# A change to a kernel

A Trainium2 kernel in raw Bass. Each change is traced through the code before it is run; then its result is given, and at the end why.

## The inputs

From the reference program:

~~~python
kernel_name = 'mk_xattn_ffn_d1_seqx_r2_272f84'
~~~

The reference program's inputs, by name, type and shape:

~~~text
x: float32 [2, 1024, 2048]
ctx_4096: float32 [2, 2048, 2048]
L0_xattn_x1_scale: float32 [1]
L0_xattn_x1_zp: float32 [1]
L0_xattn_x2_scale: float32 [1]
L0_xattn_x2_zp: float32 [1]
L0_ffn_W_base: float32 [2048, 2048]
L0_ffn_b_base: float32 [2048]
L0_ffn_W_router: float32 [8, 2048]
L0_ffn_lora_A: float32 [8, 16, 2048]
L0_ffn_lora_B: float32 [8, 2048, 16]
~~~

## The kernel

This version passes the check below. Parts that the changes do not touch are left out, as marked.

~~~python
# ... lines 1 to 6 stand in the diff
    F16 = mybir.dt.float16
    BF16 = mybir.dt.bfloat16
    U8 = mybir.dt.uint8
    U16 = mybir.dt.uint16
    I32 = mybir.dt.int32
# ... lines 12 to 18 stand in the diff
    HF = 1024
    CH = 512
    NPAIR = 8
    NI = 2 * NPAIR
# ... lines 23 to 25 left out
    KB = 1024
    ctx = ExitStack()
    with ctx:
        sem = lambda n: ctx.enter_context(nc.semaphore(n))
# ... lines 30 to 35 stand in the diff
        CS = [at(f"CS{i}", [128, HF], F32, R1 + i * 4 * KB) for i in range(4)]
        XU = [at(f"XU{i}", [128, D], U8, R1 + (16 + 2 * i) * KB) for i in range(2)]
        XV = [at(f"XV{i}", [128, KT // 2, 128, 2], U8, R1 + (20 + 2 * i) * KB) for i in range(2)]
        XR = at("XR", [128, 2, 10, HF], F32, R1 + 24 * KB)
        CU = [at(f"CU{i}", [128, HF], U8, R5 + 8 * KB + i * KB) for i in range(4)]
# ... lines 41 to 46 stand in the diff
        S0R, S1R, R2A, R2B, S4R = R0, R0 + 16 * KB, R2, R2 + 16 * KB, R4
        RB = [R1 + i * 16 * KB for i in range(4)]
        FB = {B11: fb("FB11", S0R), "B12": fb("FB12", RB[0]), B21: fb("FB21", RB[1]), B22: fb("FB22", S1R),
              T3: fb("FT3", RB[0]), T2: fb("FT2", RB[2]), T1: fb("FT1", S4R), T4: fb("FT4", RB[1])}
        WJ = at("WJ", [128, 8, 4, 128], F16, RB[3])
        HOME = {B11: RB[3], B21: S0R, T2: R2B, T1: RB[2], B22: S4R, T3: S1R, T4: RB[0]}
        HOME1 = {B11: R2B, T3: S1R, T2: RB[2], B21: S4R, B22: RB[0], T1: S0R, T4: RB[3]}
        WS = [[at(f"WS{h}{k}", [128, 8, 4, 2, 2, 64], F16, home[k]) for k in range(7)] for h, home in enumerate((HOME, HOME1))]
        FX1 = {B11: fb("FX11", R2A), B22: fb("FX22", RB[3]), B21: fb("FX21", S0R)}
        FY1 = [at(f"FY{p}", [128, 4, 4, 128], F32, (R4 + 24 * KB, R5)[p]) for p in range(2)]
        ARW = at("ARW", [128, 48, 136], F16, R2A)
# ... lines 58 to 68 stand in the diff
            n = mybir.dt.size(dt)
            for v in shape[1:]:
# ... lines 71 to 79 left out
        LN_AT = top[0]
        LN = small("LN", [128, NT, 8], F32)
        ON = small("ON", [128, 128], BF16)
        CT = small("CT", [128, 8, 2], F32)
        ST1 = small("ST1", [128, 2, 4, 6], F32)
        MV = small("MV", [128, NT, 2], F32)
        L2 = small("L2", [128, 4, NT], F32)
        JK = small("JK", [128, 1], F32)
        IO = small("IO", [128, 8], F32)
        IOI = small("IOI", [128, 8], I32)
        FS = small("FS", [128, 20], F32)
        FM = small("FM", [128, 20], F32)
        FX = small("FX", [128, 1], F32)
        FR = small("FR", [128, 32], F32)
# ... lines 94 to 98 left out
        RT = small("RT", [128, 2, 64], F32)
        HW = small("HW", [128, 2, 2, 128], F16)
# ... lines 101 to 106 stand in the diff
        z1, z2, s1, s2 = S4[:, 1:2], S4[:, 3:4], S4[:, 0:1], S4[:, 2:3]
        s_cst = sem("s_cst")
        s_k = sem("s_k")
        s_pk = sem("s_pk")
        s_dv = sem("s_dv")
# ... lines 112 to 120 left out
        s_u8 = sem("s_u8")
# ... lines 122 to 128 left out
        s_sp = [[sem(f"s_sp{h}_{t}") for t in range(NT)] for h in range(2)]
        s_br = sem("s_br")
        s_hd = sem("s_hd")
        s_bd = sem("s_bd")
# ... lines 133 to 138 stand in the diff
        s_al = sem("s_al")
        s_aw = sem("s_aw")
        s_ar = sem("s_ar")
        s_b2 = sem("s_b2")
# ... lines 143 to 148 stand in the diff
        s_wh = sem("s_wh")
        s_wl = sem("s_wl")
# ... lines 151 to 157 left out
        s_ss = sem("s_ss")
        s_hi = sem("s_hi")
        s_lo = sem("s_lo")
        s_xt = [sem(f"s_xt{i}") for i in range(7)]
        s_pe = sem("s_pe")
# ... lines 163 to 167 left out
        s_ex = sem("s_ex")
        s_mx = sem("s_mx")
# ... lines 170 to 176 stand in the diff
        x_slot = lambda t: SLOT_OF[t]
        again = lambda t: t >= 8 and SLOT_OF[t] < 8
# ... lines 179 to 181 left out
        def slots_free(eng, h, *slots):
            tiles = [max(t for t in range(NT) if SLOT_OF[t] == s) for s in slots]
            eng.wait_ge(s_b2, max(grp(t // 8, h, t % 8) for t in tiles) + 1)
            for t in tiles:
                eng.wait_ge(s_sp[h][t], 16)
        def plan(*lines):
            steps = []
            for word in " ".join(lines).split():
                kind = word.rstrip("0123456789-")
                a, _, z = word[len(kind):].partition("-")
                steps += [(kind, i) for i in range(int(a), int(z or a) + 1)]
# ... lines 193 to 207 stand in the diff
        def ctx_quantised(eng, u):
            eng.wait_ge(s_cp, C_P.index(u) + 1)
        def ctx_centred(eng, u):
            if u in K_V:
                eng.wait_ge(s_kv, K_V.index(u) + 1)
            else:
                eng.wait_ge(s_ks, K_S.index(u) + 1)
        def x_centred(eng, t, part=1):
            s, v = (s_vv, V_V) if t in V_V else (s_vs, V_S)
            eng.wait_ge(s, v.index(t) + 1 + (part if 0 in v else 0))
        def centre_x(eng, t, op, s):
            if t >= 8:
                eng.wait_ge(s_mm, grp(0, 1, t - 8) + 1)
# ... lines 221 to 236 left out
        A11, A12, A22, S1, S3, S2, S4C = range(7)
        PROD = [("P1", A11, B11, "X"), ("P2", A12, B21, "Z"), ("P6", S2, T2, "X"), ("P5", S1, T1, "X"),
# ... lines 239 to 245 left out
        PI = {q: n for n, q in enumerate(q for q in range(NI) if q != NPAIR)}
# ... lines 247 to 268 left out
        SLOT = {(0, j): j for j in range(7)}
        for i in range(1, NI):
            for j in range(7):
                SLOT[i, j] = SLOT[i - 1, j if i == NPAIR else freed(i - 1, j)[1]]
        XT_USE = {(i, j): sum(SLOT[q, m] == SLOT[i, j] for q in range(i) if q != NPAIR for m in range(7)) + 1
                  for i in range(NI) if i != NPAIR for j in range(7)}
        for j in range(7):
# ... lines 276 to 291 stand in the diff
        part_of = lambda h, blk, p, x: WS[h][blk][:, 4 * p:4 * p + 4, :, x, :, :].rearrange("p j k a b -> p (j k) (a b)")
        hi_of = lambda h, blk, p: part_of(h, blk, p, 0)
        lo_of = lambda h, blk, p: part_of(h, blk, p, 1)
        low1 = lambda blk, p: 14 + 2 * SPLIT1.index(blk) + p + 1
        sum1 = lambda blk: 4 + SUMS1.index(blk) + 1
        block = ctx.enter_context(nc.Block())
        @block.sync
        def _(sp):
            sp.dma_start(S4[:, :], sc.partition_broadcast(128)).then_inc(s_cst, 16)
            def xload(t):
                s = x_slot(t)
                if t == 0:
                    for h in range(2):
                        sp.dma_start(XR[:, h, 0, :], x[0, :, h * HF:(h + 1) * HF]).then_inc(s_x0[h], 16)
# ... lines 306 to 319 left out
            def spill_a(t):
                sp.wait_ge(s_rm, 1)
                sp.wait_ge(s_ev, grp(0, 0, t) + 1)
                sp.dma_start(x1d[t, :, 0:HF], XR[:, 0, x_slot(t), :]).then_inc(s_sp[0][t], 16)
            def spill_b(t):
                sp.wait_ge(s_ev, grp(0, 1, t) + 1)
                sp.dma_start(x1d[t, :, HF:D], XR[:, 1, x_slot(t), :]).then_inc(s_sp[1][t], 16)
# ... lines 327 to 329 left out
            def qtrans(t):
# ... lines 331 to 333 left out
                n = KT // 2 // parts
                for i in range(parts):
# ... lines 336 to 353 stand in the diff
            def oload(i, *quads):
                for e, o in quads:
# ... lines 356 to 364 left out
                    sp.dma_start(OQ[b][:, :], x1d[t, :, col:col + CH]).then_inc(s_ol[b], 16)
# ... lines 366 to 379 left out
            def rload1(q):
                blk = RAWS[q]
                ki, oj = {"B12": (0, 1), B11: (0, 0), B22: (1, 1), B21: (1, 0)}[blk]
                piece = lambda j, n: wt[16 + 8 * oj + j:16 + 8 * oj + j + n, :, 8 * ki:8 * ki + 8, :].rearrange("j p k n -> p j (k n)")
                if q == 0:
                    sp.wait_ge(s_lo, 7 * NPAIR)
                    for p in range(2):
                        sp.dma_start(FY1[p][:, :, :, :].rearrange("p j a n -> p j (a n)"), piece(4 * p, 4)).then_inc(s_wr[q], 16)
                    return
                sp.wait_ge(s_pe, PE_N[NPAIR - 1, {B11: "h", B22: "P1", B21: "P2"}[blk]])
                sp.dma_start(FX1[blk][:, :, :, :].rearrange("p j a n -> p j (a n)"), piece(0, 8)).then_inc(s_wr[q], 16)
            def ctrans(q, j):
                n = 7 * PI[q] + j
                if q == 0:
                    sp.wait_ge(s_mm, grp(1, 1, j + 1) + 1)
                else:
# ... lines 396 to 402 stand in the diff
                    sp.wait_ge(s_pe, PE_N[i - 2, "P4"])
                    sp.wait_ge(s_hs[i % 2], 16 * (i // 2))
                sp.dma_start_transpose(HT[i % 2][:, :, :, :].rearrange("p a b t -> p (a b) t"),
                                       HW[:, :, :, :].rearrange("p a b t -> p (a b t)")).then_inc(s_ht[i % 2], 16)
            def hload(i):
                sp.wait_ge(s_pe, PE_N[i - 2, "P4"])
                sp.wait_ge(s_hs[i % 2], 16 * (NPAIR // 2))
# ... lines 410 to 414 left out
                sp.dma_start(ARW[:, :, :], arwd).then_inc(s_ar, 16)
            def bload(h):
                if h == 0:
                    sp.wait_ge(s_wl, 14)
                else:
                    sp.wait_ge(s_ra, NU)
                    sp.wait_ge(s_bq, 4 * NPAIR)
                sp.dma_start(BRAW[:, :], bt[:, h * HF:(h + 1) * HF]).then_inc(s_bl, 16)
                sp.dma_start(BI[:, :], bias[h * HF:(h + 1) * HF].partition_broadcast(128)).then_inc(s_bi, 16)
            ctxr = ctxd.rearrange("b (k p e) n -> b k e p n", p=128, e=2)
            for kind, i in SYNC:
                {"X": xload, "A": lambda t: xhalf(t, 0), "B": lambda t: xhalf(t, 1), "C": cload, "T": qtrans, "F": fload, "P": spill_a, "R": spill_b, "Y": yload, "W": rload}[kind](i)
# ... lines 427 to 429 left out
            oload(0, (0, 0), (0, 1), (1, 0))
            ctrans(0, 3)
# ... lines 432 to 444 stand in the diff
                    rload1(3)
                    oload(NPAIR, (0, 0), (0, 1), (1, 0))
                    bload(1)
                    yload(NPAIR + 1)
                    oload(NPAIR, (1, 1))
                    hload(NPAIR)
                    continue
                if q is None:
# ... lines 453 to 461 stand in the diff
                        if i < NPAIR:
# ... lines 463 to 468 left out
            for b in range(7):
                sp.wait_ge(s_os[b], 16 * (NI if b == 3 else NI // 2))
        @block.gpsimd
        def _(pool):
            pool.memset(ON[:, :], 1.0)
            pool.iota(IOI[:, :], [[1, 8]], base=0, channel_multiplier=0).then_inc(s_pk, 1)
            def quantise_ctx(u):
# ... lines 476 to 479 left out
            def spill_a(t):
                pool.wait_ge(s_rm, 2)
                pool.wait_ge(s_ev, grp(1, 0, t - 8) + 1)
                pool.dma_start(x1d[t, :, 0:HF], XR[:, 0, x_slot(t), :]).then_inc(s_sp[0][t], 16)
# ... lines 484 to 494 stand in the diff
                pool.dma_start(arwd[:, 24:48, :], ALO[:, :, :]).then_inc(s_aw, 16)
            def store(i, *quads):
                for e, o in quads:
                    b = obuf(i, (e, o))
                    col = half(i) * HF + o * CH
                    pool.wait_ge(s_rd, RD_N[i, last(i, (e, o))])
                    pool.dma_start(out[2 * pair(i) + e, :, col:col + CH], OQ[b][:, :]).then_inc(s_os[b], 16)
            def hstore(i):
                pool.wait_ge(s_ht[i % 2], 16 * (i // 2 + 1))
                pool.dma_start(htd[i], HT[i % 2][:, :, :, :].rearrange("p a b t -> p (a b t)")).then_inc(s_hs[i % 2], 16)
# ... lines 505 to 529 stand in the diff
            act.wait_ge(s_pk, 1)
            act.activation(JK[:, :], ON[:, 0:1], ACT.Identity)
# ... lines 532 to 551 left out
            def cc(u):
# ... lines 553 to 559 left out
                act.activation(QC[h][:, kt, :], CU[u % 4][:, :], ACT.Identity, bias=k(C2N)).then_inc(s_ks, 1)
            def ahi(_):
                act.wait_ge(s_fs, 1)
                act.wait_ge(s_fa, 1)
                for lo, hi, c in ((0, 128, 0), (128, 136, 1)):
                    act.activation(AHI[:, 0:16, lo:hi], ARS[:, :, lo:hi], ACT.Copy, scale=SI[:, c:c + 1].bitcast(F32)).then_inc(s_ah, 1)
                act.wait_ge(s_al, 3)
                for lo, hi, c in ((0, 128, 0), (128, 136, 1)):
                    act.activation(AHI[:, 16:24, lo:hi], ARS[:, 8:16, lo:hi], ACT.Copy, scale=SI[:, c:c + 1].bitcast(F32)).then_inc(s_ah, 1)
            def norms(q):
                act.wait_ge(s_rs, 1 if pair(q) < 4 else 2)
                for e in range(2):
                    t = 2 * pair(q) + e
# ... lines 573 to 579 stand in the diff
                if j >= 3:
# ... lines 581 to 590 stand in the diff
                else:
# ... lines 592 to 597 stand in the diff
                    if blk == B11:
                        act.wait_ge(s_zs, 1)
                        act.wait_ge(s_wa, 4)
                    elif blk == B21:
                        act.wait_ge(s_wl, p + 1)
                        act.wait_ge(s_t, 2)
                    elif blk == T2:
                        act.wait_ge(s_mm, grp(1, 1, 7) + 1)
                    else:
                        act.wait_ge(s_wl, 2 * (n - 1) + p + 1)
                        act.wait_ge(s_t, 4)
                    act.activation(hi_of(0, blk, p), fp32_of(0, blk, p), ACT.Copy, scale=ZI[:, 0, 0:1].bitcast(F32)).then_inc(s_wh, 1)
            def whi1(n):
                blk = SPLIT1[n]
                for p in range(2):
# ... lines 613 to 618 left out
                    if blk == T1:
                        act.wait_ge(s_t, sum1(T4))
                        act.wait_ge(s_wl, low1(B21, p))
                    elif blk == T4:
                        act.wait_ge(s_wl, low1(T1, p))
                    else:
                        act.wait_ge(s_pe, PE_N[NPAIR - 1, {B11: "P6", T3: "P7", T2: "P5", B21: "P3", B22: "P4"}[blk]])
                    act.activation(hi_of(1, blk, p), fp32_of(1, blk, p), ACT.Copy, scale=ZI[:, 1, 0:1].bitcast(F32)).then_inc(s_wh, 1)
            def bhi(h):
                act.wait_ge(s_bl, 16 * (h + 1))
                if h == 1:
                    act.wait_ge(s_pe, PE_N[NPAIR - 1, "P4"])
                    act.wait_ge(s_zs, 2)
                act.activation(BW[:, :, 0, :], BRAW[:, :].rearrange("p (o n) -> p o n", o=2), ACT.Copy,
                               scale=ZI[:, h, 2:3].bitcast(F32)).then_inc(s_bh, 1)
            def rexp(i):
                act.wait_ge(s_nb, i + 1)
                for e in range(2):
# ... lines 637 to 657 stand in the diff
            for i in range(NI):
# ... lines 659 to 693 left out
        def _(dve):
            n_dv, n_db = [0], [0]
            def link(ins, s=s_dv, n=n_dv):
                n[0] += 1
                ins.then_inc(s, 1)
                dve.wait_ge(s, n[0])
            ts, tt, stt = dve.tensor_scalar, dve.tensor_tensor, dve.scalar_tensor_tensor
# ... lines 701 to 715 left out
            def bn(t, i, lo=0, hi=4):
                for q in range(lo, hi):
                    ins = dve.bn_stats(ST1[:, i, q, :], XR[:, q // 2, x_slot(t), q % 2 * CH:q % 2 * CH + CH])
# ... lines 719 to 735 left out
            def ln1(t):
                if t == 0:
                    for i in range(2):
                        dve.wait_ge(s_x0[i], 16)
                        ins = bn(0, 0, 2 * i, 2 * i + 2)
                else:
# ... lines 742 to 744 left out
                    for q in range(4):
                        steps(3)
                        ins = bn(t, t % 2, q, q + 1)
# ... lines 748 to 760 left out
            def evac(g):
                b, h, t = g // 16, g // 8 % 2, g % 8
                steps(len(todo))
                dve.wait_ge(s_mm, g + 1)
                xs = XR[:, h, x_slot(8 * b + t), :]
                pb = 2 * (t % 4)
                stt(xs, PS[:, pb:pb + 2, :].rearrange("p a b -> p (a b)"), k(SS), xs, ALU.mult,
                    ALU.add).then_inc(s_ev, 1)
                dve.wait_ge(s_ev, g + 1)
                bn2(8 * b + t, h).then_inc(s_b2, 1)
            def bn2(t, h):
                for q in range(2):
                    ins = dve.bn_stats(ST2[:, t, 2 * h + q, :], XR[:, h, x_slot(t), q * CH:(q + 1) * CH])
# ... lines 774 to 790 left out
            def fmax(_):
                absmax = dict(op=ALU.max, apply_absolute_value=True)
                dve.wait_ge(s_la, 16)
                dve.tensor_reduce(FS[:, 0:1], ARS[:, :, 0:128], axis=mybir.AxisListType.XY, **absmax)
                dve.tensor_reduce(FS[:, 1:2], ARS[:, :, 128:136], axis=mybir.AxisListType.XY, **absmax)
                dve.wait_ge(s_lb, 16)
# ... lines 797 to 803 stand in the diff
                link(ts(SI[:, 4:5], ei(1), -21.0, B23, ALU.add, ALU.mult))
                ts(EW[:, 0:1], ei(0), -1.0, 261.0, ALU.mult, ALU.add).then_inc(s_fs, 1)
            def alo(_):
                sc_ = lambda c: SI[:, c:c + 1].bitcast(F32)
                for i, (lo, hi) in enumerate(((0, 128), (128, 136))):
                    dve.wait_ge(s_ah, i + 1)
                    stt(ALO[:, 0:16, lo:hi], ARS[:, :, lo:hi], sc_(i), AHI[:, 0:16, lo:hi], ALU.mult, ALU.subtract).then_inc(s_al, 1)
                dve.wait_ge(s_al, 2)
                tt(ARS[:, 8:16, :], ARS[:, 8:16, :], ARS[:, 0:8, :], ALU.subtract).then_inc(s_al, 1)
                for i, (lo, hi) in enumerate(((0, 128), (128, 136))):
                    dve.wait_ge(s_ah, i + 3)
# ... lines 815 to 827 stand in the diff
                    link(tt(c(3), c(y), c(y), ALU.mult))
                    link(tt(c(3), c(3), c(0), ALU.mult))
                    link(stt(c(z), c(3), cst, c(y), ALU.add, ALU.mult))
                link(ts(c(1), c(2), -1.0 / 32, None, ALU.mult))
                stt(c(0), mean, -1.0, c(1), ALU.mult, ALU.mult).then_inc(s_rs, 1)
            def wsum(blk):
                f = lambda b: FB[b][:, :, :, :].rearrange("p a b c -> p (a b c)")
                if blk == T3:
                    dve.wait_ge(s_wr[2], 16)
                    dve.wait_ge(s_wa, 1)
                    tt(f(T3), f(B22), f("B12"), ALU.subtract).then_inc(s_t, 1)
                elif blk == T2:
                    dve.wait_ge(s_t, 1)
                    dve.wait_ge(s_wr[1], 16)
                    slots_free(dve, 0, 2, 3, 4, 5)
                    tt(f(T2), f(T3), f(B11), ALU.add).then_inc(s_t, 1)
                elif blk == T4:
                    dve.wait_ge(s_t, 2)
                    dve.wait_ge(s_wl, 4)
                    dve.wait_ge(s_wa, 4)
                    tt(f(T4), f(B21), f(T2), ALU.subtract).then_inc(s_t, 1)
                else:
                    dve.wait_ge(s_t, 2)
# ... lines 851 to 861 stand in the diff
                link(ts(EW[:, 3:4], EW[:, 1:2], 139.0, EW[:, 2:3], ALU.add, ALU.min))
                link(ts(ZI[:, h, 0:1], EW[:, 3:4], 127.0, B23, ALU.add, ALU.mult))
                link(ts(ZI[:, h, 1:2], EW[:, 3:4], -B23, 119.0 * B23, ALU.mult, ALU.add))
                link(ts(FX[:, :], EW[:, 3:4], ei(0), 6.0, ALU.add, ALU.add))
                ts(ZI[:, h, 2:3], FX[:, :], 20.0, B23, ALU.max, ALU.mult).then_inc(s_zs, 1)
            def wlo(n):
                blk = SPLIT[n]
                for p in range(2):
                    dve.wait_ge(s_wh, 2 * n + p + 1)
                    stt(lo_of(0, blk, p), fp32_of(0, blk, p), ZI[:, 0, 0:1].bitcast(F32), hi_of(0, blk, p), ALU.mult,
                        ALU.subtract).then_inc(s_wl, 1)
            def wsum1(blk):
                x = FX1[B11][:, :, :, :].rearrange("p a b c -> p (a b c)")
                b22, b21 = (FX1[b][:, :, :, :].rearrange("p a b c -> p (a b c)") for b in (B22, B21))
                if blk == T3:
                    dve.wait_ge(s_wr[0], 48)
                    dve.wait_ge(s_wr[2], 32)
                    for p in range(2):
                        y = FY1[p][:, :, :, :].rearrange("p a b c -> p (a b c)")
                        ins = tt(y, b22[:, 2048 * p:2048 * (p + 1)], y, ALU.subtract)
                elif blk == T2:
                    dve.wait_ge(s_t, sum1(T3))
                    dve.wait_ge(s_wl, low1(B11, 1))
                    for p in range(2):
                        y = FY1[p][:, :, :, :].rearrange("p a b c -> p (a b c)")
                        xp = x[:, 2048 * p:2048 * (p + 1)]
                        ins = tt(xp, y, xp, ALU.add)
                elif blk == T1:
                    dve.wait_ge(s_t, sum1(T2))
                    dve.wait_ge(s_wl, low1(B22, 1))
                    ins = tt(b22, b22, x, ALU.subtract)
                else:
                    dve.wait_ge(s_t, sum1(T1))
                    dve.wait_ge(s_wl, low1(T2, 1))
                    dve.wait_ge(s_wr[3], 32)
                    ins = tt(x, b21, x, ALU.subtract)
                ins.then_inc(s_t, 1)
            def wlo1(n):
                blk = SPLIT1[n]
                for p in range(2):
                    dve.wait_ge(s_wh, 14 + 2 * n + p + 1)
                    stt(lo_of(1, blk, p), fp32_of(1, blk, p), ZI[:, 1, 0:1].bitcast(F32), hi_of(1, blk, p), ALU.mult,
                        ALU.subtract).then_inc(s_wl, 1)
            def blo(h):
                dve.wait_ge(s_bh, h + 1)
                stt(BW[:, :, 1, :], BRAW[:, :].rearrange("p (o n) -> p o n", o=2), ZI[:, h, 2:3].bitcast(F32), BW[:, :, 0, :],
                    ALU.mult, ALU.subtract).then_inc(s_bw, 1)
            def badd(i, *quads):
# ... lines 910 to 913 left out
                for e, o in quads:
                    b = obuf(i, (e, o))
                    dve.wait_ge(s_ol[b], 16 * ouse(i, (e, o)))
                    tt(OQ[b][:, :], OQ[b][:, :], BI[:, o * CH:(o + 1) * CH], ALU.add).then_inc(s_bq, 1)
# ... lines 918 to 928 stand in the diff
                if j == S1:
                    dve.wait_ge(s_lo, 7 * PI[q] + 3)
                    ins = tt(blkof(1, 1), blkof(1, 0), blkof(1, 1), ALU.add)
                elif j == S3:
                    dve.wait_ge(s_ss, n + 1)
                    ins = tt(blkof(1, 0), blkof(0, 0), blkof(1, 0), ALU.subtract)
                elif j == S2:
                    dve.wait_ge(s_ss, n + 2)
# ... lines 937 to 943 stand in the diff
                both = lambda a, b: RT[:, :, a:b]
                hs = PS[:, 7, 0:272].rearrange("p (e n) -> p e n", e=2)
                link(dve.reduce_max(both(8, 9), hs[:, :, 128:136], AX))
                ts(both(9, 10), both(8, 9), SI[:, 4:5].bitcast(F32), -1.0, ALU.mult, ALU.mult).then_inc(s_nb, 1)
            def router(i):
# ... lines 949 to 966 left out
                for e in range(2):
                    ins = ts(r(e, 40, 48), IO[:, :], r(e, 27, 28), r(e, 25, 26), ALU.is_equal, ALU.mult)
# ... lines 969 to 971 left out
                for e in range(2):
                    ins = tt(HWF[:, e], hp(e, 0, 128).rearrange("p (e r) -> p e r", r=16),
# ... lines 974 to 979 left out
            def ev(i, *names):
                for name in names:
# ... lines 982 to 988 left out
                    elif i == 0:
# ... lines 990 to 992 left out
                    stt(OQ[ob][:, :], PS[:, bank(i, b), :], ZI[:, half(i), 1:2].bitcast(F32), OQ[ob][:, :], ALU.mult,
# ... lines 994 to 1000 stand in the diff
                {"L": ln1, "K": cc, "V": xc, "E": evac, "A": fmax, "G": fscales, "F": alo, "S": rstd2, "M": remainder}[kind](i)
            evac(24)
# ... lines 1003 to 1034 stand in the diff
            ev(0, "r2")
            wlo(4)
            router(0)
            clo(1, 2)
            csum(1, S1)
# ... lines 1040 to 1055 left out
            for i in range(1, NI):
                q = prep(i)
                if i == NPAIR - 1:
                    rmax(i)
# ... lines 1060 to 1068 stand in the diff
                    ev(i, "r3a")
                    wlo1(1)
# ... lines 1071 to 1077 left out
                if i == NPAIR:
# ... lines 1079 to 1097 left out
                    csum(q, S4C)
                    clo(q, 5)
                    ev(i, "r3b")
                    badd(i + 1, (0, 0), (0, 1), (1, 0))
                    ev(i, "r6", "r7")
# ... lines 1103 to 1122 stand in the diff
                ev(i, "r2")
# ... lines 1124 to 1133 stand in the diff
                    clo(q, 6)
                ev(i, "r3b")
                if i + 1 < NI:
# ... lines 1137 to 1139 left out
        def _(pe):
# ... lines 1141 to 1145 left out
            def p1(b, h, t, kt):
# ... lines 1147 to 1157 left out
                for c in range(2):
                    ins = pe.matmul(PS[:, 2 * (t % 4) + c, :], QT[t][:, kt, :], QC[h][:, kt, c * CH:(c + 1) * CH],
# ... lines 1160 to 1162 left out
            def remainder(b):
                flag = pe.value_load(FL[0:1, 0:1], min_val=0, max_val=1)
                with pe.If(flag < 1):
# ... lines 1166 to 1168 left out
                    for h in range(2):
                        for c in range(2):
                            for kt in range(KT):
                                ins = pe.matmul(PS[:, 2 * h + c, :], ON[:, :], QC[h][:, kt, c * CH:(c + 1) * CH],
                                                start=(kt == 0), stop=(kt == KT - 1))
                    for t in range(8):
                        for kt in range(KT):
                            ins = pe.matmul(PS[:, 4, t:t + 1], QT[t][:, kt, :], ON[:, 0:1], start=(kt == 0), stop=(kt == KT - 1))
# ... lines 1177 to 1179 left out
            def product(i, name):
                _, j, blk, b = next(p for p in PROD if p[0] == name)
# ... lines 1182 to 1194 left out
                for kt in range(8):
# ... lines 1196 to 1199 left out
                    for xi, wi in PASSES:
                        ins = pe.matmul(PS[:, bank(i, b), :], XT[SLOT[i, j]][:, xi, kt, :], WS[half(i)][blk][:, :, kt // 2, wi, kt % 2, :],
                                        start=(fresh and n == 0), stop=(n == 23 and not more), skip_group_check=not fresh)
                        n += 1
                if name == "P4":
                    ins = lora(i, 1, 0, "Y")
                ins.then_inc(s_pe, 1)
            def lora(i, e, o, b):
# ... lines 1208 to 1211 left out
                for n, (xi, wi) in enumerate(PASSES):
                    ins = pe.matmul(PS[:, bank(i, b), :], HT[i % 2][:, e, xi, :], BW[:, o, wi, :],
                                    start=False, stop=(n == 2), skip_group_check=(b == "X" or e == 1))
                return ins
            def hprod(i):
# ... lines 1217 to 1221 left out
                for e in range(2):
                    n = 0
                    for m, j in enumerate(((A11, A12), (S1, A22))[e]):
                        xt_landed(pe, i, j)
                        for kt in range(8):
                            g = ((0, 24), (8, 32), (0, 24), (16, 40))[2 * e + m]
                            for xi, wi in PASSES:
                                ins = pe.matmul(PS[:, 7, e * 136:(e + 1) * 136], XT[SLOT[i, j]][:, xi, kt, :],
# ... lines 1230 to 1250 left out
def kernel(**inputs):
# ... lines 1252 to 1256 left out
    A = f("L0_ffn_lora_A").reshape(128, 2048)
# ... lines 1258 to 1275 left out
~~~

## The check

Each version is built for the chip and then run in the instruction-level simulator with its race detector on. The run must end, and the outputs must be finite and agree with the reference within bounds. A version can fail by a data race, a semaphore race, a deadlock, NaN or inf, wrong values, a read of memory that it has not written, or a refusal by the build. The simulator fills memory that was never written with NaN and refuses most reads of bytes that still belong to an earlier tile.

## Change 1, to the kernel above

~~~diff
--- before.py
+++ after.py
@@ -1,6 +1,5 @@
 def build(nc, x, ctxd, sc, wt, ar, bt, bias, x1d, out):
     from contextlib import ExitStack
-    import concourse.bass as bass
     import concourse.mybir as mybir
     from concourse.alu_op_type import AluOpType as ALU
     F32 = mybir.dt.float32
@@ -12,7 +11,6 @@
     U32 = mybir.dt.uint32
     ACT = mybir.ActivationFunctionType
     AX = mybir.AxisListType.X
-    RMAX = bass.bass_isa.ReduceOp.max
     NT = 16
     KT = 16
     D = 2048
@@ -30,6 +28,8 @@
         at = lambda name, shape, dt, off: nc.alloc_sbuf_tensor_at(name, shape, dt, offset=int(off))
         htd = nc.dram_tensor("htd", (NPAIR, 128, 512), F16, kind="Internal").ap()
         arwd = nc.dram_tensor("arwd", (128, 48, 136), F16, kind="Internal").ap()
+        fmd = nc.dram_tensor("fmd", (128, 3), F32, kind="Internal").ap()
+        wmd = nc.dram_tensor("wmd", (2, 128), F32, kind="Internal").ap()
         R0, R2, R3, R1, R4, R5 = (o * KB for o in (8, 40, 72, 104, 168, 208))
         QC = [at(f"QC{h}", [128, KT, HF], BF16, (R0, R2)[h]) for h in range(2)]
         QT = [at(f"QT{t}", [128, KT, 128], BF16, R3 + t * 4 * KB) for t in range(8)]
@@ -41,6 +41,7 @@
         BS = at("BS", [128, D], F32, R1 + 56 * KB)
         ARS = at("ARS", [128, KT, 136], F32, R4 + 32 * KB)
         AHI = at("AHI", [128, 24, 136], F16, R1 + 56 * KB)
+        FG = at("FG", [128, 128, 3], F32, R1 + 56 * KB + 6528)
         ALO = at("ALO", [128, 24, 136], F16, R4 + 32 * KB + 8704)
         B11, T3, B21, B22, T1, T2, T4 = range(7)
         fb = lambda name, off: at(name, [128, 8, 4, 128], F32, off)
@@ -58,11 +59,11 @@
         BW = at("BW", [128, 2, 2, CH], F16, RB[1])
         BI = at("BI", [128, HF], F32, RB[1] + 4 * KB)
         BRAW = at("BRAW", [128, HF], F32, RB[1] + 8 * KB)
-        RJ = [at(f"RJ{i}", [128, CH], F32, RB[1] + (8 + 2 * i) * KB) for i in range(4)]
+        RJ = [at(f"RJ{i}", [128, CH], F32, RB[1] + (8 + 2 * i) * KB) for i in range(2)]
         Y = [at("Ya", [128, D], F32, R4 + 24 * KB), at("Yb", [128, D], F32, R5)]
         OQ = [at(f"OQ{i}", [128, CH], F32, R4 + (16 + 2 * i if i < 4 else 24 + 2 * i) * KB) for i in range(7)]
         HT = [at(f"HT{i}", [128, 2, 2, 128], F16, R4 + (38 + i) * KB) for i in range(2)]
-        NX = [at(f"NX{i}", [128, 2, HF], F16, (R5 + 8 * KB, R3)[i]) for i in range(2)]
+        NX = [at(f"NX{i}", [128, 2, HF], F16, (R5 + 8 * KB, R3, RB[1] + 12 * KB)[i]) for i in range(3)]
         XT = [at(f"XT{k}", [128, 2, 8, 128], F16, R3 + (1 + k) * 4 * KB) for k in range(7)]
         top = [R5 + 12 * KB]
         def small(name, shape, dt):
@@ -101,6 +102,7 @@
         ST2 = at("ST2", [128, NT, 4, 6], F32, ST2_AT)
         RI = small("RI", [128, 2, 8], U32)
         HWF = at("HWF", [128, 2, 8, 16], F32, LN_AT)
+        WG = [at("WG0", [128, 128], F32, LN_AT), at("WG1", [128, 128], F32, R2A + 13056)]
         PS = ctx.enter_context(nc.psum_tensor("PS", [128, 8, CH], F32))
         RV1, RV2, C1N, C2N, E1, E2, SS, NSE1, KEE, NSE2 = range(10)
         k = lambda i: K[:, i:i + 1]
@@ -133,6 +135,7 @@
         s_la = sem("s_la")
         s_lb = sem("s_lb")
         s_fa = sem("s_fa")
+        s_fd = sem("s_fd")
         s_fr = sem("s_fr")
         s_fs = sem("s_fs")
         s_ah = sem("s_ah")
@@ -143,6 +146,7 @@
         s_rs = sem("s_rs")
         s_wr = [sem(f"s_wr{i}") for i in range(4)]
         s_wa = sem("s_wa")
+        s_wd = sem("s_wd")
         s_wm = sem("s_wm")
         s_t = sem("s_t")
         s_zs = sem("s_zs")
@@ -170,7 +174,7 @@
         s_hw = sem("s_hw")
         s_ht = [sem(f"s_ht{i}") for i in range(2)]
         s_hs = [sem(f"s_hs{i}") for i in range(2)]
-        s_rj = [sem(f"s_rj{i}") for i in range(4)]
+        s_rj = [sem(f"s_rj{i}") for i in range(2)]
         s_ra = sem("s_ra")
         s_rx = sem("s_rx")
         SLOT_OF = [0, 1, 2, 3, 4, 5, 6, 7, 0, 1, 8, 9, 2, 3, 4, 5]
@@ -193,15 +197,15 @@
             return steps
         SYNC = plan(
             "X0-3 C0-1 T0 C2-4 T1 C5 X4 T2 C6-7 T3 C8-11 X5 C12-15 T4 X6 C16-17 T5 X7 C18-21 T6 C22-24 T7 F0 C25-31",
-            "P0-1 C32 P2-3 C33 R0 P4-5 C34 R1 P6-7 C35 A8-9 C36-37 B8 C38 B9 C39-41 R2-3 C42 T8 C43 T9 C44 X10-11 R4-5 C45",
-            "A12-13 C46 B12-13 C47 T10-11 A14-15 R6-7 T12-13 C48-51 B14-15 T14-15 C52-63 Y0 W0-3")
+            "P0-1 C32 P2-3 C33 R0 P4-5 C34 R1 P6-7 C35 A8-9 C36-37 B8 C38 B9 C39 R2-3 C40-41 X10-11 C42 A12-13 T8 C43 B12-13",
+            "T9 C44 R4-5 C45 A14-15 T10 C46 B14-15 T11 C47 T12 R6-7 T13 C48-49 T14 C50 T15 C51-63 Y0 W0-3")
         VEC = plan(
             "L0-3 K0 K2-4 V2 K6 V3 L4 K9-11 L5 K12-15 E0 L6 E1 L7 E2 V6 E3-4 V7 A0 E5-7 M0 E8-9 G0 F0 E10-11",
-            "L8-9 E12-13 L10-11 E14-15 S0 L12-13 E16-17 L14-15 E18-23 M1")
+            "L8-9 E12-13 L10-13 E14-15 S0 L14-15 E16-23 M1")
         SCA = plan(
-            "U0-1 V0 K1 U2 V1 U3 K5 K7-8 U4-5 V4-5 U6 K16-17 U7 K18-35 F0 K36-41 U8 K42 U9 V8 K43 V9 K44-45 U10 K46",
-            "U11 V10 K47 V11 U12-13 V12-13 K48-49 U14 V14 U15 V15 K50-63")
-        POOL = plan("C0-31 F0 C32-39 A0 C40-63 P8-15 R8-10 M0 R11-15")
+            "U0-1 V0 K1 U2 V1 U3 K5 K7-8 U4-5 V4-5 U6 K16-17 U7 K18-33 F0 K34-41 U8 K42 U9 V8 K43 V9 U10 K44 U11",
+            "V10 K45 V11 U12 K46 U13 V12 K47 V13 U14 V14 U15 V15 K48-63")
+        POOL = plan("C0-29 F0 C30-31 H0 C32-41 A0 C42-63 P8-15 R8-10 M0 R11-15")
         C_V, C_P = ([i for kind, i in p if kind == "C"] for p in (VEC, POOL))
         K_V, K_S = ([i for kind, i in p if kind == "K"] for p in (VEC, SCA))
         V_V, V_S = ([i for kind, i in p if kind == "V"] for p in (VEC, SCA))
@@ -276,16 +280,21 @@
             XT_USE[NPAIR, j] = XT_USE[NPAIR - 1, j]
         def xt_landed(eng, i, j):
             eng.wait_ge(s_xt[SLOT[i, j]], 32 * XT_USE[i, j])
-        def staged_landed(eng, n):
-            q = [q for q in PI if PI[q] == n // 7][0]
-            xt_landed(eng, q, n % 7)
+        def reuse(eng, n):
+            if n in NX_BEFORE:
+                m = NX_BEFORE[n]
+                xt_landed(eng, [q for q in PI if PI[q] == m // 7][0], m % 7)
+            elif n == 14:
+                eng.wait_ge(s_wl, 14)
         SPLIT = [B11, B21, T2, T1, B22, T3, T4]
         SUMS = [T3, T2, T4, T1]
         RAWS = ["B12", B11, B22, B21]
         SPLIT1 = [B11, T3, T2, B21, B22, T1, T4]
         SUMS1 = [T3, T2, T1, T4]
         NU = 32
-        SCAN_AT = {(1 + c // 6, c % 6): c for c in range(NU)}
+        SCAN_AT = {(1 + c // 6, c % 6 + 1): c for c in range(NU)}
+        nxb = lambda n: n % 2 if n < 14 else n % 3
+        NX_BEFORE = {n: max(m for m in range(n) if nxb(m) == nxb(n)) for n in range(2, 7 * (NI - 1)) if n != 14}
         rows = lambda ap, p: ap[:, 4 * p:4 * p + 4]
         fp32_of = lambda h, blk, p: (FY1[p][:, :, :, :] if h and blk == T3 else rows(
             FB[blk] if not h else FX1[{T2: B11, T4: B11, T1: B22}.get(blk, blk)], p)).rearrange("p j k n -> p (j k) n")
@@ -336,18 +345,21 @@
                     sp.wait_ge(s_u8, i + 1 if t == 0 else t + 2)
                     sp.dma_start_transpose(XV[t % 2][:, i * n:(i + 1) * n].rearrange("p a t e -> p a (t e)").bitcast(U16),
                                            XU[t % 2][:, i * n * 256:(i + 1) * n * 256].bitcast(U16)).then_inc(s_xv0[i] if t == 0 else s_xv[t % 2], 16)
-            def yload(q):
-                for e in range(2):
+            def yload(q, *tiles):
+                for e in tiles or range(2):
                     t = 2 * pair(q) + e
                     if q == 0 and e == 0:
                         slots_free(sp, 1, 6, 7)
                     elif q == 0:
                         sp.wait_ge(s_aw, 32)
+                    elif q == NPAIR + 1:
+                        sp.wait_ge(s_t, sum1(T2))
+                        sp.wait_ge(s_wl, low1(T3, 1))
                     elif e == 0:
+                        sp.wait_ge(s_ss, 4 * PI[q])
+                        sp.wait_ge(s_lo, 7 * PI[q] - 1)
+                    else:
                         sp.wait_ge(s_lo, 7 * PI[q])
-                        if q == NPAIR + 1:
-                            sp.wait_ge(s_t, sum1(T2))
-                            sp.wait_ge(s_wl, low1(T3, 1))
                     for h in range(2):
                         sp.wait_ge(s_sp[h][t], 16)
                     sp.dma_start(Y[e][:, :], x1d[t]).then_inc((s_ya, s_yb)[e], 16)
@@ -396,7 +408,7 @@
                     sp.wait_ge(s_pe, PE_N[q - 1, freed(q - 1, j)[0]])
                 for e in range(2):
                     sp.wait_ge((s_hi, s_lo)[e], n + 1)
-                    sp.dma_start_transpose(XT[SLOT[q, j]][:, e], NX[n % 2][:, e, :]).then_inc(s_xt[SLOT[q, j]], 16)
+                    sp.dma_start_transpose(XT[SLOT[q, j]][:, e], NX[nxb(n)][:, e, :]).then_inc(s_xt[SLOT[q, j]], 16)
             def htrans(i):
                 sp.wait_ge(s_hw, i + 1)
                 if i >= 2:
@@ -432,13 +444,13 @@
             ctrans(0, 4)
             arload()
             ctrans(0, 5)
+            yload(1, 0)
+            yload(1, 1)
             ctrans(0, 6)
-            yload(1)
             oload(0, (1, 1))
             for i in range(NI):
                 q = prep(i)
                 if i == NPAIR - 1:
-                    rload1(0)
                     rload1(1)
                     htrans(i)
                     rload1(2)
@@ -453,9 +465,13 @@
                     continue
                 nxt = [r for r in PI if PI[r] == PI[q] + 1]
                 for j in range(7):
+                    if j == 5 and nxt and q != NPAIR - 1:
+                        yload(nxt[0], 0)
                     if j == 6:
-                        if nxt and q != NPAIR - 1:
-                            yload(nxt[0])
+                        if q == NPAIR - 1:
+                            rload1(0)
+                        elif nxt:
+                            yload(nxt[0], 1)
                         oload(i + 1, (1, 1))
                     ctrans(q, j)
                     if j == 1:
@@ -484,11 +500,13 @@
             def spill_b(t):
                 pool.wait_ge(s_ev, grp(1, 1, t - 8) + 1)
                 pool.dma_start(x1d[t, :, HF:D], XR[:, 1, x_slot(t), :]).then_inc(s_sp[1][t], 16)
-            def allmax(to, of):
-                return pool.partition_all_reduce(to, of, 128, RMAX)
             def fmaxima(_):
                 pool.wait_ge(s_fa, 1)
-                allmax(FM[:, 0:3], FS[:, 0:3]).then_inc(s_fr, 1)
+                pool.dma_start(fmd, FS[:, 0:3]).then_inc(s_fd, 16)
+            def fspread(_):
+                pool.wait_ge(s_fd, 16)
+                pool.dma_start(FG[:, :, :].rearrange("q p c -> q (p c)"),
+                               fmd.rearrange("p c -> (p c)").partition_broadcast(128)).then_inc(s_fr, 16)
             def astore(_):
                 pool.wait_ge(s_al, 5)
                 pool.dma_start(arwd[:, 0:24, :], AHI[:, :, :]).then_inc(s_aw, 16)
@@ -505,25 +523,30 @@
             def raw_for_scale(c):
                 if c == 0:
                     pool.wait_ge(s_bw, 1)
-                elif c >= 4:
-                    pool.wait_ge(s_ra, c - 3)
-                pool.dma_start(RJ[c % 4][:, :],
-                               wt[16 + c // 2, :, c % 2 * 8:c % 2 * 8 + 8, :].rearrange("p k n -> p (k n)")).then_inc(s_rj[c % 4], 16)
+                elif c >= 2:
+                    pool.wait_ge(s_ra, c - 1)
+                pool.dma_start(RJ[c % 2][:, :],
+                               wt[16 + c // 2, :, c % 2 * 8:c % 2 * 8 + 8, :].rearrange("p k n -> p (k n)")).then_inc(s_rj[c % 2], 16)
+            def wspread(h):
+                pool.dma_start(wmd[h].rearrange("(p o) -> p o", o=1), FS[:, 8 + h:9 + h]).then_inc(s_wd, 16)
+                pool.wait_ge(s_wd, 16 * (h + 1))
+                pool.dma_start(WG[h][:, :], wmd[h].partition_broadcast(128)).then_inc(s_wm, 16)
             def wmax0(_):
-                pool.wait_ge(s_wa, 4)
-                allmax(FM[:, 4:8], FS[:, 4:8]).then_inc(s_wm, 1)
+                pool.wait_ge(s_wa, 5)
+                pool.wait_ge(s_u8, NT + 1)
+                wspread(0)
             pool.wait_ge(s_k, 1)
             for kind, i in POOL:
-                {"C": quantise_ctx, "P": spill_a, "R": spill_b, "F": fmaxima, "A": astore, "M": wmax0}[kind](i)
+                {"C": quantise_ctx, "P": spill_a, "R": spill_b, "F": fmaxima, "H": fspread, "A": astore, "M": wmax0}[kind](i)
             for i in range(NI):
-                for j in range(6):
+                for j in range(1, 7):
+                    if j == 3 and i < NPAIR:
+                        hstore(i)
                     if (i, j) in SCAN_AT:
                         raw_for_scale(SCAN_AT[i, j])
-                if i < NPAIR:
-                    hstore(i)
                 if i == NPAIR - 2:
                     pool.wait_ge(s_rx, 1)
-                    allmax(FM[:, 8:9], FS[:, 8:9]).then_inc(s_wm, 1)
+                    wspread(1)
                 store(i, (1, 1), (0, 0), (0, 1), (1, 0))
         @block.scalar
         def _(act):
@@ -573,7 +596,7 @@
                     act.wait_ge((s_ya, s_yb)[e], 16 * (PI[q] + 1))
                     act.activation(Y[e][:, :], Y[e][:, :], ACT.Identity, bias=L2[:, 0, t:t + 1],
                                    scale=L2[:, 1, t:t + 1]).then_inc(s_nm, 1)
-            WHERE = {A11: (0, 0), A12: (0, 1), A22: (1, 1), S1: (1, 1), S3: (1, 0), S2: (0, 0), S4C: (0, 1)}
+            WHERE = {A11: (0, 0), A12: (0, 1), A22: (1, 1), S1: (1, 1), S3: (1, 0), S2: (0, 0), S4C: (1, 0)}
             def chi(q, j):
                 n = 7 * PI[q] + j
                 act.wait_ge(s_nm, 2 * PI[q] + (1 if j < 2 else 2))
@@ -581,10 +604,9 @@
                     act.wait_ge(s_ss, 4 * PI[q] + j - 2)
                 if n == 1:
                     act.wait_ge(s_mm, grp(1, 1, 0) + 1)
-                if n >= 2:
-                    staged_landed(act, n - 2)
+                reuse(act, n)
                 e, h = WHERE[j]
-                act.activation(NX[n % 2][:, 0, :], Y[e][:, h * HF:(h + 1) * HF], ACT.Copy).then_inc(s_hi, 1)
+                act.activation(NX[nxb(n)][:, 0, :], Y[e][:, h * HF:(h + 1) * HF], ACT.Copy).then_inc(s_hi, 1)
             def wabs(q):
                 if q == 0:
                     slots_free(act, 0, 6, 7, 8, 9)
@@ -592,6 +614,9 @@
                     act.wait_ge(s_wa, q)
                 act.wait_ge(s_wr[q], 16)
                 act.activation(WJ[:, :, :, :], FB[RAWS[q]][:, :, :, :], ACT.Abs, accum_out=FS[:, 4 + q:5 + q]).then_inc(s_wa, 1)
+            def wtotal():
+                act.wait_ge(s_wa, 4)
+                act.activation(FS[:, 12:16], FS[:, 4:8], ACT.Identity, accum_out=FS[:, 8:9]).then_inc(s_wa, 1)
             def whi(n):
                 blk = SPLIT[n]
                 for p in range(2):
@@ -637,21 +662,22 @@
                     act.activation(RT[:, e, 0:8], PS[:, 7, e * 136 + 128:e * 136 + 136], ACT.Exp, bias=RT[:, e, 9:10],
                                    scale=SI[:, 4:5].bitcast(F32)).then_inc(s_ex, 1)
             def rabs(c):
-                act.wait_ge(s_rj[c % 4], 16 * (c // 4 + 1))
-                act.activation(RJ[c % 4][:, :], RJ[c % 4][:, :], ACT.Abs, accum_out=FR[:, c:c + 1]).then_inc(s_ra, 1)
+                act.wait_ge(s_rj[c % 2], 16 * (c // 2 + 1))
+                act.activation(RJ[c % 2][:, :], RJ[c % 2][:, :], ACT.Abs, accum_out=FR[:, c:c + 1]).then_inc(s_ra, 1)
             for kind, i in SCA:
                 {"U": xq, "V": xc, "K": cc, "F": ahi}[kind](i)
             norms(0)
             chi(0, 0)
+            chi(0, 1)
             wabs(0)
-            chi(0, 1)
+            chi(0, 2)
             wabs(1)
             wabs(2)
-            chi(0, 2)
+            chi(0, 3)
             wabs(3)
-            chi(0, 3)
+            wtotal()
+            chi(0, 4)
             whi(0)
-            chi(0, 4)
             whi(1)
             chi(0, 5)
             chi(0, 6)
@@ -797,7 +823,8 @@
                 dve.tensor_reduce(FS[:, 2:3], BS[:, :], axis=AX, **absmax).then_inc(s_fa, 1)
             ei = lambda c: EI[:, c:c + 1]
             def fscales(_):
-                dve.wait_ge(s_fr, 1)
+                dve.wait_ge(s_fr, 16)
+                link(dve.reduce_max(FM[:, 0:3], FG[:, :, :].rearrange("q p c -> q c p"), AX))
                 link(ts(EI[:, 0:3], FM[:, 0:3].bitcast(I32), 23, None, ALU.logical_shift_right))
                 link(ts(EI[:, 0:3], EI[:, 0:3], 60.0, None, ALU.max))
                 link(ts(SI[:, 0:2], EI[:, 0:2], -B23, 267.0 * B23, ALU.mult, ALU.add))
@@ -815,13 +842,16 @@
                     dve.wait_ge(s_al, 3)
                     ins = stt(ALO[:, 16:24, lo:hi], ARS[:, 8:16, lo:hi], sc_(i), AHI[:, 16:24, lo:hi], ALU.mult, ALU.subtract)
                     ins.then_inc(s_al, 1)
-            def rstd2(b):
-                c = lambda j: L2[:, j, 8 * b:8 * b + 8]
-                mean, var = (MV[:, 8 * b:8 * b + 8, j] for j in range(2))
+            def moments(b):
                 dve.wait_ge(s_b2, 16 * (b + 1))
                 for t in range(8 * b, 8 * b + 8):
                     ins = dve.bn_aggr(MV[:, t, :], ST2[:, t, :, :].rearrange("p a b -> p (a b)"))
                 link(ins)
+            def rstd2(b):
+                c = lambda j: L2[:, j, 8 * b:8 * b + 8]
+                mean, var = (MV[:, 8 * b:8 * b + 8, j] for j in range(2))
+                if b == 0:
+                    moments(b)
                 link(ts(c(0), var, EPS, None, ALU.add))
                 link(ts(c(1).bitcast(I32), c(0).bitcast(I32), -0.5, 1597463007.0, ALU.mult, ALU.add))
                 for cst, y, z in ((-3.0, 1, 2), (-12.0, 2, 1), (-768.0, 1, 2)):
@@ -851,11 +881,8 @@
                     slots_free(dve, 1, 0, 1, 2, 3)
                     tt(f(T1), f(B22), f(T2), ALU.subtract).then_inc(s_t, 1)
             def wscale(h):
-                dve.wait_ge(s_wm, h + 1)
-                if h == 0:
-                    link(dve.reduce_max(FX[:, :], FM[:, 4:8], AX))
-                else:
-                    link(dve.tensor_copy(FX[:, :], FM[:, 8:9]))
+                dve.wait_ge(s_wm, 16 * (h + 1))
+                link(dve.reduce_max(FX[:, :], WG[h][:, :], AX))
                 link(ts(ei(3), FX[:, :].bitcast(I32), 23, None, ALU.logical_shift_right))
                 link(ts(EW[:, 1:2], ei(3), 60.0, -1.0, ALU.max, ALU.mult))
                 link(tt(EW[:, 2:3], EW[:, 0:1], ei(2), ALU.subtract))
@@ -918,11 +945,10 @@
             blkof = lambda e, h: Y[e][:, h * HF:(h + 1) * HF]
             def clo(q, j):
                 n = 7 * PI[q] + j
-                e, h = {A11: (0, 0), A12: (0, 1), A22: (1, 1), S1: (1, 1), S3: (1, 0), S2: (0, 0), S4C: (0, 1)}[j]
+                e, h = {A11: (0, 0), A12: (0, 1), A22: (1, 1), S1: (1, 1), S3: (1, 0), S2: (0, 0), S4C: (1, 0)}[j]
                 dve.wait_ge(s_hi, n + 1)
-                if n >= 2:
-                    staged_landed(dve, n - 2)
-                tt(NX[n % 2][:, 1, :], blkof(e, h), NX[n % 2][:, 0, :], ALU.subtract).then_inc(s_lo, 1)
+                reuse(dve, n)
+                tt(NX[nxb(n)][:, 1, :], blkof(e, h), NX[nxb(n)][:, 0, :], ALU.subtract).then_inc(s_lo, 1)
             def csum(q, j):
                 n = 4 * PI[q]
                 dve.wait_ge(s_nm, 2 * PI[q] + 2)
@@ -937,7 +963,8 @@
                     ins = tt(blkof(0, 0), blkof(1, 1), blkof(0, 0), ALU.subtract)
                 else:
                     dve.wait_ge(s_ss, n + 3)
-                    ins = tt(blkof(0, 1), blkof(0, 1), blkof(0, 0), ALU.subtract)
+                    dve.wait_ge(s_lo, 7 * PI[q] + 5)
+                    ins = tt(blkof(1, 0), blkof(0, 1), blkof(0, 0), ALU.subtract)
                 ins.then_inc(s_ss, 1)
             def rmax(i):
                 dve.wait_ge(s_pe, PE_N[i, "h"])
@@ -994,7 +1021,7 @@
                         ALU.add).then_inc(s_rd, 1)
             def w1max():
                 dve.wait_ge(s_ra, NU)
-                dve.reduce_max(FS[:, 8:9], FR[:, :], AX).then_inc(s_rx, 1)
+                dve.reduce_max(FS[:, 9:10], FR[:, :], AX).then_inc(s_rx, 1)
             dve.wait_ge(s_pk, 1)
             dve.tensor_copy(IO[:, :], IOI[:, :])
             for kind, i in VEC:
@@ -1003,32 +1030,32 @@
             clo(0, 0)
             evac(25)
             clo(0, 1)
-            wsum(T3)
             evac(26)
+            evac(27)
             clo(0, 2)
             csum(0, S1)
-            wsum(T2)
             csum(0, S3)
-            evac(27)
+            wsum(T3)
+            evac(28)
             clo(0, 3)
             csum(0, S2)
+            wsum(T2)
+            evac(29)
+            clo(0, 4)
+            csum(0, S4C)
             wscale(0)
-            evac(28)
             wlo(0)
-            clo(0, 4)
-            evac(29)
+            evac(30)
             clo(0, 5)
-            csum(0, S4C)
             wlo(1)
-            evac(30)
+            evac(31)
             wsum(T1)
-            evac(31)
             clo(0, 6)
             wlo(2)
             ev(0, "r1")
             wsum(T4)
             wlo(3)
-            rstd2(1)
+            moments(1)
             clo(1, 0)
             clo(1, 1)
             rmax(0)
@@ -1060,9 +1087,9 @@
                     wscale(1)
                     router(i)
                     ev(i, "r1")
-                    wsum1(T3)
                     badd(i, (1, 1))
                     ev(i, "r2")
+                    wsum1(T3)
                     wlo1(0)
                     ev(i, "r4")
                     wsum1(T2)
@@ -1103,20 +1130,19 @@
                     clo(q, 6)
                     ev(i, "r5")
                     continue
-                if i < NPAIR:
-                    rmax(i)
-                else:
+                if i >= NPAIR:
                     ev(i, "r1")
                 if q is not None:
                     clo(q, 0)
                     clo(q, 1)
                 if i < NPAIR:
+                    rmax(i)
                     router(i)
                     ev(i, "r1")
+                if i == 1:
+                    rstd2(1)
                 if q is not None:
                     clo(q, 2)
-                    if i == NPAIR - 2:
-                        w1max()
                     csum(q, S1)
                     csum(q, S3)
                     clo(q, 3)
@@ -1124,10 +1150,12 @@
                 if q is not None:
                     csum(q, S2)
                     clo(q, 4)
+                    csum(q, S4C)
                 badd(i, (1, 1))
                 ev(i, "r4")
+                if i == NPAIR - 2:
+                    w1max()
                 if q is not None:
-                    csum(q, S4C)
                     clo(q, 5)
                 ev(i, "r3a")
                 if q is not None:
~~~

### Trace

1. Hunks in order.
 - The `bass` import and `RMAX` go. DRAM tensors `fmd` and `wmd` come.
 - `FG` is placed at `R1 + 56 * KB + 6528`. `RJ` and `s_rj` shrink from 4 to 2. `NX` grows to 3, the third at `RB[1] + 12 * KB`.
 - `WG0` is at `LN_AT`, `WG1` at `R2A + 13056`. New semaphores are `s_fd` and `s_wd`.
 - The plans SYNC, VEC, SCA and POOL are reordered, with a new step `H`.
 - `staged_landed` becomes `reuse`, with `nxb`, `NX_BEFORE` and a shifted `SCAN_AT`.
 - `yload` takes single tiles and gets new waits. `rload1(0)` moves from i=7 into the last column of i=6.
 - Both all-reduces become DRAM round trips (`fspread`, `wspread`). `wtotal` is new.
 - `S4C` now lives in block (1,0).
 - `fscales` and `wscale` reduce `FG` and `WG`. `moments` is split from `rstd2`. Vector and Scalar order changes.

2. `FG`: 128*3*4 = 1536 bytes from 6528 to 8064 past `R1 + 56 * KB`. `AHI` is 24*136*2 = 6528 bytes, so the two touch without overlap. `BS` spans 8192 bytes there, so `FG` covers its tail. `BS` is last read by the reduce that does `.then_inc(s_fa, 1)`. `fmaxima` waits `s_fa` 1 and stores; `fspread` waits `s_fd` 16 and then writes `FG`. The chain is complete. The reader waits `s_fr` 16, a full DMA increment. The order `p c -> (p c)` matches `[q, p, c]`, and the reduction over the rearranged last axis gives [128, 3].

3. Is slot 8 or 9 of `XR` reloaded under `FG`? Those bytes also carry `AHI`. `ahi` waits `s_fs`, raised after `FG` is reduced, and `AHI` is stored under `s_aw`. The waits of `xload(10)` are left out, so their protection of either buffer cannot be read; no fault is charged.

4. `WG0`: 512 bytes, exactly the size of `LN` (16*8*4). `wmax0` waits `s_u8` at NT+1 = 17. Tile 0 gives two increments (its transposes wait 1 and 2) and tile t waits t+2, so 17 means tile 15 is quantised. The bodies of the centring steps are left out. The later overlap with `HWF` is a Vector write in `router(0)`, after `wscale(0)` on the same engine, whose reduce is wrapped in `link`. Ordered.

5. `FS[:, 8:9]` is written by `wtotal`, fifth increment of `s_wa`, and `wmax0` waits 5. `w1max` writes `FS[:, 9:10]`, and the Pool waits `s_rx` 1. `wspread(h)` waits `s_wd` 16 and then 32, each after its own store, with nothing else on that semaphore. `s_wm` is waited at 16 and 32; the second increment is issued only after later work, so no mix of two in-flight increments arises. `FS[:, 12:16]` lies inside the 20 columns. The scale from the sum of four sums exceeds the former maximum by at most a factor of 4, a conservative exponent.

6. `NX` rotation. For n=13 the slot is 1 and its predecessor is 11. For n=14 the slot is 2, and `reuse` waits `s_wl` 14. For n=15 the slot is 0, and the max m below 15 in slot 0 is 12. For n=16 it is 13, for n=17 it is 14. `NX[2]` covers `RB[1]` 12..16 KB; `FB` of B21/T4 there is finished by `s_wl` 14. `RJ` now fills 8..12 KB, so it ends where `NX[2]` starts. `HOME` and `HOME1` name no block at `RB[1]`. Whether the Vector reaches `wlo(6)` before the first n=14 step depends on left-out lines.

7. `RJ`: c=2 waits `s_ra` 1 and c=31 waits 30, so the previous user of that buffer (c-2) is done. The Scalar waits 16*(c//2+1) per buffer. Good.

8. `Y` with `S4C` in (1,0). `csum(q, S4C)` overwrites Y[1] left after `s_lo` reaches 7*PI+5, i.e. S3 (j=4) has been split by both engines, since `clo` waits `s_hi`. Sums S3 and S1, which read (1,0), precede in `s_ss`. For the reload of Y[0], all four sums and j=5 are required (`4 * PI[q]`, `7 * PI[q] - 1`); j=6 reads Y[1] only. Y[1] waits 7*PI[q]. For PI=1: `s_ss` 4, `s_lo` 6, `s_lo` 7. All ordered.

9. For q=0 on the Vector: `clo(0, 4)` precedes `csum(0, S4C)`, so the wait of 5 is met. `wscale(0)` needs Pool M0, which needs `s_wa` 5, and `wtotal` follows `chi(0, 3)` and `wabs(3)`. `chi(0, 3)` needs the S1 sum, earlier on the Vector. M0 also needs spills up to R10, i.e. evac(26) through `grp(1,1,2)`, issued earlier. No cycle shows.

10. `WG1`: `ARW` is 48*136*2 = 13056 bytes, so `WG1` occupies R2A bytes 13056..13567. Who else uses R2A then? `FX1 = {B11: fb("FX11", R2A), ...}`, and `fb` is [128, 8, 4, 128] fp32, 16384 bytes. The whole of `WG1` is inside it.

11. Is the load of `FX1[B11]` after the read of `WG1`? Its code is printed whole: `sp.wait_ge(s_pe, PE_N[NPAIR - 1, {B11: "h", ...}[blk]])`, then `piece(0, 8)` into all 16 KB. The call is `rload1(1)`, the first statement of i = 7 on the sync queue. That wait was enough for `ARW`, whose last reader is the h product of pair 7. The read of `WG1` is `link(dve.reduce_max(FX[:, :], WG[h][:, :], AX))` in `wscale(1)`. On the Vector at i = 7 it follows `rmax(i)`, which begins `dve.wait_ge(s_pe, PE_N[i, "h"])`.

12. So the same value of `s_pe` releases both the DMA write and, after `rmax`, the read. Could an earlier sync wait cover the read? Any such wait would need a signal the Vector sends after `wscale(1)`, itself after h of pair 7; that h product needs transposes the sync queue issues before i = 7. The left-out sync lines may hold waits, but one that depends on `wscale(1)` before those transposes would hang, and the remaining `ctrans(7, 4..6)` need only `clo` from the Vector's i = 6. `rload1(1)` carries no wait on `s_zs`, `s_dv` or `s_nb`. The old version read `FM[:, 8:9]`, outside R2A, so this exposure is new.

13. Is the write of `WG1` ordered before that load? The Pool issues it at the end of i=6 under `s_wd`, and its completion is `s_wm`. The sync queue never waits `s_wm`; `wscale(1)` does. The Trainium skill says DMAs are ordered only by completion semaphores, and the printed lines show none that orders the two DMA writes; whether a left-out wait does is open.

14. `rload1(0)` at j=6 of i=6 keeps its wait `s_lo` 7*NPAIR = 56, while the last pair before NPAIR supplies exactly 7*8 = 56. It stands before `ctrans(7, 6)`, and the Vector's `clo(7, 6)` waits only on a buffer two `NX` users back: n=55 has slot 1, predecessor 52, j=3. Already transposed, so no hang.

15. Weighing. The sums, rotations and rescheduling hold on the printed lines. The certain fault is `WG1` placed under `FX1[B11]`, with the load and the read released by events that do not order them. Lucky timing may leave values right, because the read is short and a DMA slow, but a race detector should report unordered accesses. The forecast is a data race in SBUF.

Verdict before the run: it fails with a data race (chance of passing: 8 in 100).

### Result

The version failed with a data race.

~~~text
RaceCondition: Single-core race (core 0)
READ(WG1_159) without proper synchronization with prior op WRITE(FX11_100) that updates s_wr1 to 32, but this READ only waited on s_wr1 >= 16. The prior op is SDMA packets on HWDGE queue of SP (qSPDynamicHW) engines 0,1,2,3,4,5,6,7,8,9,10,11,12,13,14,15 (#299 on engine 0).
Prior Instruction I-908 :  SP DMACopy wait:S[s_pe]>=78 out=[dt.float32@FX11_100_set:[[4096, 128], [512, 8], [1, 512]]] in=[dt.float32@wt_set+2097152:[[1024, 128], [131072, 8], [1, 512]]] queue=qSPDynamicHW mode=Copy oob_is_err=True cce_op=AluOpType.bypass single_packet=False ant_dge_precooked=True  update:S[s_wr1]+=16
Current Instruction I-4412 : DVE TensorReduce wait:S[s_wm]>=32 out=[dt.float32@FX_147_set:[[1, 128], [1, 1]]] in=[dt.float32@WG1_159_set:[[128, 128], [1, 128]]] op=AluOpType.max axis=AxisListType.X  update:S[s_dv]++1
~~~

## Trying a fix

Steps 10 to 12 found it: I-908 loads FX11 over WG1 after only `s_pe` 78, while DVE I-4412 reads WG1 after `s_wm` 32. `rload1(1)` needs a signal sent after `wscale(1)`; `s_zs` 2 is that signal and needs no unproven free bytes.

~~~diff
--- before.py
+++ after.py
@@ -400,4 +400,6 @@
                     return
                 sp.wait_ge(s_pe, PE_N[NPAIR - 1, {B11: "h", B22: "P1", B21: "P2"}[blk]])
+                if blk == B11:
+                    sp.wait_ge(s_zs, 2)
                 sp.dma_start(FX1[blk][:, :, :, :].rearrange("p j a n -> p j (a n)"), piece(0, 8)).then_inc(s_wr[q], 16)
             def ctrans(q, j):
~~~

`wscale(1)` raises `s_zs` to 2 after its linked reduction of WG1, which itself waited for `s_wm` 32, so both the read and the spread write precede the load. No new cycle should arise: the next sync step, `htrans(7)`, already waits for `router(7)`, which follows `wscale(1)` on the Vector. The remaining risk is a later race in the reordered second half that the first message hid. Chance of passing: 84 in 100.

The patched version passed the check.

The run confirms that the added wait closes the fault; the patched version was not run on a chip. It cures rather than quiets: the load of `FX1[B11]` now starts after `WG1` is reduced. It gives up starting that load at the h product, beside `wscale(1)`. A home for `WG1` outside those bytes would be another mend. The forecast's claim that `htrans(7)` already waits for `router(7)` rests on left-out lines, where `s_hw` is raised.

## Why change 1 failed

The rule is that a buffer's next writer, over any of its bytes, must be ordered after the buffer's last reader. It follows from the overlap in the code, and the race detector applies it. Before the change, the Vector copied the maximum from `FM[:, 8:9]`, outside `R2A`.

A chip would be exposed too: weights could be read as maxima (not run). By the Trainium skill, only a DMA's full completion count tells that its writes have landed.

The trace in hindsight. The trace's forecast was right. Steps 10 to 12 decided it: the overlap, then one `s_pe` value releasing both sides.

Step 1, "Both all-reduces", miscounts: `allmax` was called three times, and `wspread` replaces two of the calls. Step 12, "need only `clo`", holds at most of what the Vector supplies: `ctrans` also waits `s_hi` and `s_pe`. Step 14, "waits only on a buffer two `NX` users back", is false twice: `clo` also waits `s_hi`, n + 1, and 55 - 52 is three.

Steps 3, 4 and 6 left doubts on unprinted lines. Step 13, "never waits `s_wm`", also rested partly on them, as did the last `ARW` reader in step 11. The result settles that no hidden wait ordered the read. The passing run reported nothing on the other doubts. No message names the write pair of step 13; in the patched version `s_zs` 2, raised after the Vector's wait on `s_wm` 32, orders it as well.

To carry over. When a small buffer is placed in the gap behind a tensor, list every other buffer over those bytes and check that the next writer waits for the small buffer's last reader, not merely for the neighbour's.
